# Pacing of the Pool engine's result gathers, and the schedule of the combine steps

A Trainium2 kernel in raw Bass, reviewed for correctness before it was run.

## The reference

~~~python
import numpy as np
import jax
import jax.numpy as jnp
def _softmax(x, axis=-1):
    return jax.nn.softmax(x, axis=axis)
def _gelu(x):
    return jax.nn.gelu(x, approximate=True)
def _silu(x):
    return jax.nn.silu(x)
def _sigmoid(x):
    return jax.nn.sigmoid(x)
def _layernorm(x, axis=-1, eps=1e-05):
    m = jnp.mean(x, axis=axis, keepdims=True)
    v = jnp.var(x, axis=axis, keepdims=True)
    return (x - m) / jnp.sqrt(v + eps)
def _scatter_add(tgt, idx, src, axis=0):
    return tgt.at[idx].add(src)
def _segment_sum(src, seg, n):
    return jax.ops.segment_sum(src, seg, n)
kernel_name = 'mk_vit_tower_d1_tok_img256_r4_9300f0'
def setup_inputs(seed: int=0):
    np.random.seed(seed)
    _w = jnp.asarray
    def _rec_inputs():
        import jax
        import jax.numpy as jnp
        _rk = jax.random.key(seed)
        x = 7.22013e-05 + 1.00017 * jax.random.normal(jax.random.fold_in(_rk, 1), (4, 1, 1024, 64), jnp.float32)
        return x
    x = _rec_inputs()
    def _L0_tok_setup():
        import jax, jax.numpy as jnp
        import numpy as np
        T, D_IN, D_INT, D_OUT, B = (1024, 64, 64, 64, 8)
        key = jax.random.key(seed)
        ks = jax.random.split(key, 12)
        s_in = 1.0 / np.sqrt(D_IN)
        s_int = 1.0 / np.sqrt(D_INT)
        return {'x_batched': jax.random.normal(ks[0], (B, 1, T, D_IN), dtype=jnp.float32), 'd_gamma_batched': jax.random.uniform(ks[1], (T, T), dtype=jnp.float32), 'Wq': jax.random.uniform(ks[2], (D_IN, D_INT), jnp.float32, -s_in, s_in), 'bq': jax.random.uniform(ks[3], (D_INT,), jnp.float32, -s_in, s_in), 'Wk': jax.random.uniform(ks[4], (D_IN, D_INT), jnp.float32, -s_in, s_in), 'bk': jax.random.uniform(ks[5], (D_INT,), jnp.float32, -s_in, s_in), 'Wv': jax.random.uniform(ks[6], (D_IN, D_INT), jnp.float32, -s_in, s_in), 'bv': jax.random.uniform(ks[7], (D_INT,), jnp.float32, -s_in, s_in), 'Wo': jax.random.uniform(ks[8], (D_INT, D_OUT), jnp.float32, -s_int, s_int), 'bo': jax.random.uniform(ks[9], (D_OUT,), jnp.float32, -s_int, s_int), 'prelu_a': jnp.float32(0.25)}
    _L0_tok_all = _L0_tok_setup()
    _L0_tok_in = {k: v for k, v in _L0_tok_all.items() if k in ('d_gamma_batched', 'Wq', 'bq', 'Wk', 'bk', 'Wv', 'bv', 'Wo', 'bo', 'prelu_a')}
    del _L0_tok_all
    def _L0_attn_setup():
        import jax, jax.numpy as jnp
        import numpy as np
        from jax import lax
        def _scan_combine(c1, c2):
            a1, b1 = c1
            a2, b2 = c2
            return (a1 * a2, a2 * b1 + b2)
        key = jax.random.key(seed)
        ks = jax.random.split(key, 6)
        B, L, Cin, N, Cout = (4, 1024, 64, 128, 64)
        s = 0.02
        return {'x': jax.random.normal(ks[0], (B, L, Cin), dtype=jnp.float32), 'Wx': jax.random.normal(ks[1], (Cin, N), dtype=jnp.float32) * s, 'bx': jnp.zeros((N,), dtype=jnp.float32), 'Wbc': jax.random.normal(ks[2], (Cin, 2 * N), dtype=jnp.float32) * s, 'bbc': jnp.zeros((2 * N,), dtype=jnp.float32), 'Wd': jax.random.normal(ks[3], (Cin, N), dtype=jnp.float32) * s, 'bd': jnp.zeros((N,), dtype=jnp.float32), 'Wy': jax.random.normal(ks[4], (N, Cout), dtype=jnp.float32) * s, 'by': jnp.zeros((Cout,), dtype=jnp.float32)}
    _L0_attn_all = _L0_attn_setup()
    _L0_attn_in = {k: v for k, v in _L0_attn_all.items() if k in ('Wx', 'bx', 'Wbc', 'bbc', 'Wd', 'bd', 'Wy', 'by')}
    del _L0_attn_all
    def _L0_ffn_setup():
        import jax, jax.numpy as jnp
        import numpy as np
        D_MODEL = 64
        N_EXPERTS = 16
        HIDDEN = 128
        SCALE = 0.02
        key = jax.random.key(seed)
        ks = jax.random.split(key, 5)
        x = jax.random.normal(ks[0], (4, 2048, D_MODEL), dtype=jnp.float32)
        gate_w = jax.random.normal(ks[1], (D_MODEL, N_EXPERTS), dtype=jnp.float32) * SCALE
        gate_b = jnp.zeros((N_EXPERTS,), dtype=jnp.float32)
        w1 = jax.random.normal(ks[2], (N_EXPERTS, D_MODEL, HIDDEN), dtype=jnp.float32) * SCALE
        w2 = jax.random.normal(ks[3], (N_EXPERTS, D_MODEL, HIDDEN), dtype=jnp.float32) * SCALE
        w3 = jax.random.normal(ks[4], (N_EXPERTS, HIDDEN, D_MODEL), dtype=jnp.float32) * SCALE
        return {'x': x, 'gate_w': gate_w, 'gate_b': gate_b, 'w1': w1, 'w2': w2, 'w3': w3}
    _L0_ffn_all = _L0_ffn_setup()
    _L0_ffn_in = {k: v for k, v in _L0_ffn_all.items() if k in ('gate_w', 'gate_b', 'w1', 'w2', 'w3')}
    del _L0_ffn_all
    return {'x': x, 'L0_tok_d_gamma_batched': _L0_tok_in['d_gamma_batched'], 'L0_tok_Wq': _L0_tok_in['Wq'], 'L0_tok_bq': _L0_tok_in['bq'], 'L0_tok_Wk': _L0_tok_in['Wk'], 'L0_tok_bk': _L0_tok_in['bk'], 'L0_tok_Wv': _L0_tok_in['Wv'], 'L0_tok_bv': _L0_tok_in['bv'], 'L0_tok_Wo': _L0_tok_in['Wo'], 'L0_tok_bo': _L0_tok_in['bo'], 'L0_tok_prelu_a': _L0_tok_in['prelu_a'], 'L0_attn_Wx': _L0_attn_in['Wx'], 'L0_attn_bx': _L0_attn_in['bx'], 'L0_attn_Wbc': _L0_attn_in['Wbc'], 'L0_attn_bbc': _L0_attn_in['bbc'], 'L0_attn_Wd': _L0_attn_in['Wd'], 'L0_attn_bd': _L0_attn_in['bd'], 'L0_attn_Wy': _L0_attn_in['Wy'], 'L0_attn_by': _L0_attn_in['by'], 'L0_ffn_gate_w': _L0_ffn_in['gate_w'], 'L0_ffn_gate_b': _L0_ffn_in['gate_b'], 'L0_ffn_w1': _L0_ffn_in['w1'], 'L0_ffn_w2': _L0_ffn_in['w2'], 'L0_ffn_w3': _L0_ffn_in['w3']}
def reference(x, L0_tok_d_gamma_batched, L0_tok_Wq, L0_tok_bq, L0_tok_Wk, L0_tok_bk, L0_tok_Wv, L0_tok_bv, L0_tok_Wo, L0_tok_bo, L0_tok_prelu_a, L0_attn_Wx, L0_attn_bx, L0_attn_Wbc, L0_attn_bbc, L0_attn_Wd, L0_attn_bd, L0_attn_Wy, L0_attn_by, L0_ffn_gate_w, L0_ffn_gate_b, L0_ffn_w1, L0_ffn_w2, L0_ffn_w3):
    import jax
    import jax.numpy as jnp
    def _L0_tok_ref(x_batched, d_gamma_batched, Wq, bq, Wk, bk, Wv, bv, Wo, bo, prelu_a):
        import jax, jax.numpy as jnp
        import numpy as np
        T, D_IN, D_INT, D_OUT, B = (1024, 64, 64, 64, 8)
        x = x_batched.reshape(x_batched.shape[0], T, D_IN)
        q = x @ Wq + bq
        k = x @ Wk + bk
        v = x @ Wv + bv
        scores = jnp.einsum('btd,bsd->bts', q, k)
        retained = jnp.einsum('bts,bsd->btd', d_gamma_batched * scores, v)
        y = retained @ Wo + bo
        out = jnp.where(y >= 0, y, prelu_a * y)
        return out
    def _L0_attn_ref(x, Wx, bx, Wbc, bbc, Wd, bd, Wy, by):
        import jax, jax.numpy as jnp
        import numpy as np
        from jax import lax
        def _scan_combine(c1, c2):
            a1, b1 = c1
            a2, b2 = c2
            return (a1 * a2, a2 * b1 + b2)
        x_proj = x @ Wx + bx
        BC = x @ Wbc + bbc
        delta = x @ Wd + bd
        Bm, C = jnp.split(BC, 2, axis=-1)
        A_bar = jnp.exp(-jax.nn.softplus(delta))
        B_bar = (1.0 - A_bar) * Bm
        u = B_bar * x_proj
        _, h = lax.associative_scan(_scan_combine, (A_bar, u), axis=1)
        y = C * h
        return y @ Wy + by
    def _L0_ffn_ref(x, gate_w, gate_b, w1, w2, w3):
        import jax, jax.numpy as jnp
        import numpy as np
        D_MODEL = 64
        N_EXPERTS = 16
        HIDDEN = 128
        SCALE = 0.02
        n_experts = w1.shape[0]
        logits = jnp.einsum('bsd,de->bse', x, gate_w) + gate_b
        probs = jax.nn.softmax(logits, axis=-1)
        top_probs, top_idx = jax.lax.top_k(probs, 2)
        top_probs = top_probs / jnp.sum(top_probs, axis=-1, keepdims=True)
        dispatch = jnp.sum(jax.nn.one_hot(top_idx, n_experts, dtype=x.dtype) * top_probs[..., None], axis=-2)
        h1 = jnp.einsum('bsd,edh->bseh', x, w1)
        h2 = jnp.einsum('bsd,edh->bseh', x, w2)
        hidden = jax.nn.silu(h1) * h2
        expert_out = jnp.einsum('bseh,eho->bseo', hidden, w3)
        return jnp.einsum('bseo,bse->bso', expert_out, dispatch)
    h = _L0_tok_ref(x, L0_tok_d_gamma_batched, L0_tok_Wq, L0_tok_bq, L0_tok_Wk, L0_tok_bk, L0_tok_Wv, L0_tok_bv, L0_tok_Wo, L0_tok_bo, L0_tok_prelu_a)
    h = h + _L0_attn_ref(_layernorm(h, axis=-1), L0_attn_Wx, L0_attn_bx, L0_attn_Wbc, L0_attn_bbc, L0_attn_Wd, L0_attn_bd, L0_attn_Wy, L0_attn_by)
    h = h + _L0_ffn_ref(_layernorm(h, axis=-1), L0_ffn_gate_w, L0_ffn_gate_b, L0_ffn_w1, L0_ffn_w2, L0_ffn_w3)
    return h
_drawn_inputs = setup_inputs
def setup_inputs(seed=0):
    import zlib
    import numpy as np
    out = dict(_drawn_inputs(seed))
    spreads = {'L0_attn_bx': (0.0, 0.8),
     'L0_attn_bbc': (0.0, 0.8),
     'L0_attn_bd': (0.0, 2.0),
     'L0_attn_by': (0.0, 2.0),
     'L0_ffn_gate_b': (0.0, 2.0)}
    factors = {'L0_tok_bo': 42.662,
     'L0_attn_Wx': 8.0,
     'L0_attn_Wbc': 8.0,
     'L0_attn_Wd': 8.0,
     'L0_attn_Wy': 8.0,
     'L0_ffn_gate_w': 8.0,
     'L0_ffn_w1': 8.0,
     'L0_ffn_w2': 8.0,
     'L0_ffn_w3': 8.0}
    for name, (base, spread) in spreads.items():
        noise = np.random.default_rng([zlib.crc32(name.encode()), seed]).standard_normal(out[name].shape)
        drawn = base * np.exp(spread * noise) if base else spread * noise
        out[name] = jnp.asarray(drawn.astype(out[name].dtype))
    for name, factor in factors.items():
        out[name] = (out[name] * factor).astype(out[name].dtype)
    return out
~~~

## The kernel before

This version passed the check below.

Parts that the change does not touch are left out, as marked.

~~~python
from contextlib import ExitStack
import concourse.bass as bass
from concourse import mybir
F32 = mybir.dt.float32
BF16 = mybir.dt.bfloat16
I32 = mybir.dt.int32
ALU = mybir.AluOpType
ACT = mybir.ActivationFunctionType
AX_X = mybir.AxisListType.X
PE_ENGINE = mybir.EngineType.PE
SP_ENGINE = mybir.EngineType.SP
P = 128
NB, T, D = 4, 1024, 64
CH = 128
NE, HID = 16, 128
HALVES, UNITS = 2, 4
LAST = UNITS - 1
BH = NB // HALVES
CW = T // 2
JT = T // P
UT = BH * CW // P
TT = UT // BH
STEPS = JT
ALL_STEPS = UNITS * STEPS
DENSE_UNIT = 3
ROUTED_UNITS = (0, 1, 2)
PARTS = len(ROUTED_UNITS)
GB = 4
PAIRS = GB // 2
OWN = NE
OWN_GROUPS = OWN // GB
SHARED = 2 * UT
GROUPS = (OWN + SHARED) // GB
ROUTED = PARTS * GROUPS
def part_of(u):
    return ROUTED_UNITS.index(u)
def part_and_group(n):
    return divmod(n, GROUPS)
SHARED_NO = {n: i for i, n in enumerate(n for n in range(ROUTED) if part_and_group(n)[1] >= OWN_GROUPS)}
SHARED_AT = {i: n for n, i in SHARED_NO.items()}
DENSE = 2 * NE
ALL_GROUPS = ROUTED + DENSE
ALL_PAIRS = ALL_GROUPS // 2
EPS = 1e-5
LAST_TILES = 4
COMBINES = UT // LAST_TILES
D0, X0, B0, C0, SSMCOLS = 0, 128, 256, 384, 512
BK, BQ, BX, BB, BC, BD, PRELU, BO, BY, NVEC = 0, 1, 2, 3, 4, 5, 6, 7, 8, 9
NEG_A, NEG_BO, HALF_BD, NDER = 0, 1, 2, 3
VW, VB, VO, VCOLS = 0, 128, 256, 320
CG = P + 2 * NE
BEAT = {
    "relu": (1, 1), "sq1": (2, 2), "std1": (2, 4), "tanh_table": (6, 4), "turned": (4, 4), "tanh": (14, 6),
    "keep": (15, 11), "half": (21, 21), "sqrt_table": (14, 15), "sq2": (18, 18), "std2": (18, 18), "h": (20, 21),
    "center1": (2, 2), "turn": (5, 6), "d": (7, 7), "x": (8, 8), "b": (10, 12), "c": (12, 14), "out": (15, 16),
    "center2": (16, 17), "turn_h": (20, 19), "count": (24, 21), "owner_row": (27, 14), "prelu": (0, 0),
    "var1": (0, 3), "scale1": (5, 4), "xs": (9, 10), "bx": (11, 12), "scan0": (12, 14), "scan1": (12, 15),
    "read": (13, 15), "residual": (14, 15), "var2": (17, 18), "scale2": (18, 18), "rows2": (18, 1), "rows2_late": (20, 1),
    "logits": (19, 18), "mark0": (19, 19), "one0": (22, 19), "mark1": (22, 20), "one1": (22, 21), "place": (25, 24),
    "slots": (25, 24), "spread": (25, 27), "owners": (30, 35), "weights": (24, 22), "dispatch": (4, 22),
}
ROUTING = ("count", "owner_row", "place", "slots", "spread", "owners")
DENSE_WORK = ("dispatch",)
MIX_LAG = 1
MIX_BUFS = 3
PV_LAG = 3
UB = 2 * STEPS
BEATS = UNITS * UB - 2 + PV_LAG + max(last for _, last in BEAT.values()) + 1
FIRST_PROJ_BEAT = 2
PROJ1_BEATS = {5: "V", 7: "K0", 8: "Q0", 9: "K1", 10: "Q1"}
GATE_W_BEAT = 12
SLOT_BUFS = 3
ACT_BUFS = 4
WEIGHTS_AFTER = (-2, -2, -2, -2, 3, 3, 3, 6, 7, 7, 8, 8)
GIVEN_AFTER = 10
SPREAD_AFTER = {11: (0, 1, 2, 3, 4, 5, 6, 7)}
WEIGHS = {9: 3, 10: 3, 11: 3, 12: 2, 13: 2, 14: 2, 15: 1}
X_PAIR = 4
GIVEN_PAIRS = (5, 6)
FFN_BEAT = 62
FFN_RATES = (4, 0, 0, 1, 3, 0, 0, 0, 1, 0, 1, 0, 0, 1, 1, 2, 0, 1, 1, 1, 1, 2, 4, 0, 3, 0, 1)
POOL_ORDER = ("s0", "s1", "s2", "g0", "g1", "g2")
PIECES = 4
WEIGHT_BUFS = 8
RES_BUFS = 4
GIVEN_LOADS = 8
LEAD = 2
DENSE_RUNS = (0, 0, 0, 32)
FIRST_TURN = 18
def items():
    order, e = [], 0
    for r, n in enumerate(DENSE_RUNS):
        order += [("dense", k) for k in range(e, e + n)]
        e += n
        if r < PARTS:
            order += [("routed", g) for g in range(r * GROUPS, (r + 1) * GROUPS)]
    return order
ITEMS = items()
ROUTED_POS = [ITEMS.index(("routed", g)) for g in range(ROUTED)]
DENSE_POS = [ITEMS.index(("dense", k)) for k in range(DENSE)]
COMBINE_AFTER = (16, 17, 18, 20, 22, 25)
WARM = 30
def unit_end(u):
    return UB * (u + 1) - 2 + PV_LAG
def due(name, m):
    units = ROUTED_UNITS if name in ROUTING else (DENSE_UNIT,) if name in DENSE_WORK else range(UNITS)
    return [u for u in units if m - unit_end(u) == BEAT[name][u == LAST]]
def scores_at(m):
    step = m // 2 if m % 4 == 2 else (m + 1) // 2
    return [step] if m % 4 in (2, 3) and 0 < step < ALL_STEPS else []
def pv_at(m):
    step = 2 * (m // 4 - 1) + m % 4
    return [step] if m % 4 < 2 and 0 <= step < ALL_STEPS else []
def piece_at(n):
    return n // PIECES - LEAD, n % PIECES
def expert_pieces_at(m):
    k = m - FFN_BEAT
    if not 0 <= k < len(FFN_RATES):
        return []
    first = sum(FFN_RATES[:k])
    return [piece_at(i) for i in range(first, first + FFN_RATES[k])]
def routed_pair(i):
    kind, g = ITEMS[2 * i] if 0 <= i < ALL_PAIRS else ("", 0)
    return g // 2 if kind == "routed" else None
END_AT = tuple(DENSE_POS[(c + 1) * NE - 1] // 2 + 1 for c in range(2))
TURN_AT = (max(END_AT[0] + 1, FIRST_TURN), END_AT[1])
ADD_AT = (TURN_AT[0] + 1, TURN_AT[1])
EARLY_PIECES = sum(len(expert_pieces_at(m)) for m in range(BEATS))
def out_order():
    order = []
    routed = [(u, m) for u in ROUTED_UNITS for m in range(COMBINES)]
    for n in range(ALL_PAIRS + 2):
        order += [part for part, at in zip(routed, COMBINE_AFTER) if at == n]
        if n in ADD_AT:
            order.append((DENSE_UNIT, ADD_AT.index(n)))
    return order
OUT_ORDER = out_order()
def build_layer(nc, xT, dgT, wqk, vecs, wssm, wgate, rows, wvo, wy, w12, w3, out):
    with ExitStack() as ctx:
        def sb(name, shape, dt=F32):
            return ctx.enter_context(nc.sbuf_tensor(name, shape, dt))
        def sem(name):
            return ctx.enter_context(nc.semaphore(name))
        slots_dram = [nc.dram_tensor(f"slots{r}", [GROUPS * GB * P, D], F32).ap() for r in range(PARTS)]
        given_dram = nc.dram_tensor("given", [BH, NE, CW], F32).ap()
        results_dram = [nc.dram_tensor(f"results{r}", [GROUPS * GB * P, D], F32).ap() for r in range(PARTS)]
        xs = sb("xs", [P, HALVES, T])
        kq = sb("kq", [P, HALVES, 2, T])
        dg = sb("dg", [P, 2, JT, CW])
        v = sb("v", [P, HALVES, JT, BH, D])
        mixed = sb("mixed", [P, MIX_BUFS, BH, CW])
        hT = sb("hT", [P, 2, CW])
        squares = sb("squares", [P, UT, D])
        n1 = sb("n1", [P, UT, D])
        n2 = sb("n2", [P, 2, TT, CG])
        nT = sb("nT", [P, CW])
        relu_neg = nT
        stats = sb("stats", [P, 2, 3, UT])
        tnh = sb("tnh", [P, BH, CW])
        keep = sb("keep", [P, BH, CW])
        drive = sb("drive", [P, BH, CW])
        read = tnh
        state = sb("state", [P, BH, 2, CW])
        h = sb("h", [P, UNITS, UT, D])
        wqk_sb = sb("wqk_sb", [P, 2 * P])
        wssm_sb = sb("wssm_sb", [P, SSMCOLS])
        wgate_sb = sb("wgate_sb", [P, 2 * NE])
        cg = sb("cg", [P, CG])
        center_m, gate_w = cg[:, 0:P], cg[:, P:CG]
        wv = sb("wv", [P, P])
        wy_sb = sb("wy_sb", [P, D])
        vec = sb("vec", [P, NVEC])
        der = sb("der", [P, NDER])
        row = sb("row", [P, NE])
        row_v = sb("row_v", [P, D])
        w12_sb = sb("w12_sb", [P, NE, 2 * HID])
        w12_shared = sb("w12_shared", [P, WEIGHT_BUFS, PAIRS, 2 * HID])
        w3_sb = sb("w3_sb", [P, NE * D])
        wvo_sb = mixed[0:D, 1, 1, 0:VCOLS]
        eps = sb("eps", [P, 1])
        ones_f = sb("ones_f", [P, 1])
        spare = sb("spare", [P, 4 * UNITS])
        ident = sb("ident", [P, P])
        before = sb("before", [P, P], BF16)
        ones = sb("ones", [P, P], BF16)
        rank_of = sb("rank_of", [P, NE])
        ones16 = sb("ones16", [P, NE])
        block_at = sb("block_at", [SHARED, NE])
        iota_i = sb("iota_i", [P, NE], I32)
        zeros = sb("zeros", [P, 256])
        logits = sb("logits", [P, UT, NE])
        best = sb("best", [P, 2, UT])
        top = sb("top", [P, 2, UT, NE])
        mark = sb("mark", [P, UT, NE])
        found = sb("found", [P, 2, UT, NE])
        slot = sb("slot", [P, UT, NE])
        r_b = sb("r_b", [P, 2, UT])
        chosen = sb("chosen", [P, UT + 1, NE], BF16)
        n_int = sb("n_int", [P, NE], I32)
        first_slot = sb("first_slot", [P, NE])
        slot_f = sb("slot_f", [P, 2, UT])
        slot_i = sb("slot_i", [P, PARTS, 2, UT], I32)
        is_past = sb("is_past", [SHARED, NE])
        owner_col = sb("owner_col", [SHARED, 1])
        owner_i = sb("owner_i", [1, PARTS * SHARED], I32)
        diff = sb("diff", [P, UNITS, UT])
        half_tanh = sb("half_tanh", [P, UNITS, UT])
        weight = sb("weight", [P, UNITS, UT, 2])
        slots = sb("slots", [P, SLOT_BUFS, 2 * GB, D])
        slots_t = sb("slots_t", [P, 2, 2 * PAIRS, P])
        silu = sb("silu", [P, 2, 2, PAIRS * P])
        act = sb("act", [P, ACT_BUFS, 2, PAIRS * P])
        res = xs[:, :, :].rearrange("p h (n d) -> p h n d", d=D).rearrange("p h (c n) d -> p (h c) n d", c=RES_BUFS // HALVES)
        back_v = sb("back_v", [P, PARTS, UT, 2, D])
        nT2 = sb("nT2", [P, CW])
        dispatch = sb("dispatch", [P, 2, UT, NE])
        given_t = mixed[0:NE, 0]
        sum_t = sb("sum_t", [P, 2, CW // 2])
        weighed = dg[:, :, :, :].rearrange("p a j t -> p (a j) t")
        ring = ctx.enter_context(nc.psum_tensor("ring", [P, 4, CW], F32))
        acc = ctx.enter_context(nc.psum_tensor("acc", [P, CW], F32))
        side = ctx.enter_context(nc.psum_tensor("side", [P, 2, CW], F32))
        turn = ctx.enter_context(nc.psum_tensor("turn", [P, CW], F32))
        ld_wqk, ld_vec, ld_wvo, ld_small, ld_w3 = (sem(f"ld_{n}") for n in ("wqk", "vec", "wvo", "small", "w3"))
        ld_w12 = sem("ld_w12")
        ld_shared = [sem(f"ld_shared{i}") for i in range(WEIGHT_BUFS)]
        ld_x = [[sem(f"ld_x{hh}{c}") for c in range(2)] for hh in range(HALVES)]
        ld_dg = [sem(f"ld_dg{i}") for i in range(8)]
        zeroed = sem("zeroed")
        consts_pool, consts, der_done = sem("consts_pool"), sem("consts"), sem("der_done")
        wvo_done, wv_done = sem("wvo_done"), sem("wv_done")
        cg_done, gate_w_done = sem("cg_done"), sem("gate_w_done")
        kq_proj, kq_done, v_proj, v_done = sem("kq_proj"), sem("kq_done"), sem("v_proj"), sem("v_done")
        scores_done, mixed_done, pv_done = sem("scores_done"), sem("mixed_done"), sem("pv_done")
        relu_done, prelu_done = sem("relu_done"), sem("prelu_done")
        cen_done = [sem("cen1"), sem("cen2")]
        squared = [sem("squared1"), sem("squared2")]
        var_done = [sem("var1"), sem("var2")]
        std_done = [sem("std1"), sem("std2")]
        norm_done = [sem("norm1"), sem("norm2")]
        turned, nT_done = sem("turned"), sem("nT_done")
        d_done, x_done, b_done, c_done = sem("d_done"), sem("x_done"), sem("b_done"), sem("c_done")
        tanh_done, sig_done, keep_done = sem("tanh_done"), sem("sig_done"), sem("keep_done")
        xs_done, bx_done, scan_done, read_done = sem("xs_done"), sem("bx_done"), sem("scan_done"), sem("read_done")
        wy_done, hT2_done = sem("wy_done"), sem("hT2_done")
        logits_done = sem("logits_done")
        h2_done, h_done = sem("h2_done"), sem("h_done")
        chosen_done, count_done, count_read = sem("chosen_done"), sem("count_done"), sem("count_read")
        slot_done, owner_done = sem("slot_done"), sem("owner_done")
        spread_done, owner_row = sem("spread_done"), sem("owner_row")
        diff_done, half_done = sem("diff_done"), sem("half_done")
        raw_taken, scale_done = sem("raw_taken"), sem("scale_done")
        scattered = [sem(f"scattered{i}") for i in range(PARTS)]
        ld_slots = [sem(f"ld_slots{i}") for i in range(SLOT_BUFS)]
        sturned, sin_done = sem("sturned"), sem("sin_done")
        hid_done, silu_done, act_done = sem("hid_done"), sem("silu_done"), sem("act_done")
        res_done, res_read = sem("res_done"), sem("res_read")
        stored = [sem(f"stored{i}") for i in range(RES_BUFS)]
        gathered = [sem(f"gathered{i}") for i in range(PARTS * COMBINES)]
        x_turned, nT2_done = sem("x_turned"), sem("nT2_done")
        dispatch_done, given_turned, given_done = sem("dispatch_done"), sem("given_turned"), sem("given_done")
# ... lines 262 to 286 left out
        def owner_bank(u):
            return turn[0:1, CW - SHARED:CW]
        def own_expert(block):
            return NE - 1 - block
        def hidden_banks(n):
            return ring[:, 2 * (n % 2):2 * (n % 2) + 2, :]
        def tiles(bank):
            return bank.rearrange("p (i d) -> p i d", d=D)
        def rows2(u):
            return n2[:, u % 2, :, 0:P]
        def row2(u, i):
            return n2[:, u % 2, i // BH, i % BH * D:(i % BH + 1) * D]
        def raw_logits(u):
            return n2[:, u % 2, :, P:CG].rearrange("p t (b e) -> p t b e", b=BH)
        KQ_ORDER = ("K0", "Q0", "K1", "Q1")
        def kq_bank(hh, name):
            if hh == 0:
                return side[:, 0 if name[0] == "K" else 1, :]
            return {"K0": turn[:, :], "Q0": side[:, 0, :], "K1": side[:, 1, :], "Q1": turn[:, :]}[name]
        def v_bank(hh, c):
            return (turn[:, :], acc[:, :])[c] if hh == 0 else side[:, c, :]
        def kq_part(hh, name):
            c = int(name[1])
            return kq[:, hh, 0 if name[0] == "K" else 1, c * CW:(c + 1) * CW]
        @block.sync
        def _(sp):
            def load_x(hh, c):
                sp.dma_start(xs[:, hh, c * CW:(c + 1) * CW],
                             xT[hh * BH:(hh + 1) * BH, :, c * CW:(c + 1) * CW].rearrange("b d t -> (b d) t")
                             ).then_inc(ld_x[hh][c], 16)
            def load_dg(th, jj):
                sp.dma_start(dg[:, th, 2 * jj:2 * jj + 2, :],
                             dgT[2 * jj * P:(2 * jj + 2) * P, th * CW:(th + 1) * CW]
                             .rearrange("(a p) t -> p a t", p=P)).then_inc(ld_dg[4 * th + jj], 16)
            sp.dma_start(wqk_sb[:, :], wqk).then_inc(ld_wqk, 16)
            load_x(0, 0)
            load_dg(0, 0)
            load_x(0, 1)
            for jj in range(1, 4):
                load_dg(0, jj)
            load_x(1, 0)
            load_x(1, 1)
            sp.dma_start(wgate_sb[:, :], wgate).then_inc(ld_small, 16)
            sp.dma_start(wssm_sb[:, :], wssm).then_inc(ld_small, 16)
            sp.dma_start(row[:, :], rows).then_inc(ld_small, 16)
            sp.dma_start(wy_sb[:, :], wy).then_inc(ld_small, 16)
            for jj in range(4):
                load_dg(1, jj)
            sp.wait_ge(consts, 1)
            for r in range(PARTS):
                flat = slots_dram[r].rearrange("(p z c) e -> p z (c e)", p=P, c=256 // D)
                sp.dma_start(flat, zeros[:, :].unsqueeze(1).broadcast_to([P, flat.shape[1], 256])).then_inc(zeroed, 16)
            for r in (0, D):
                sp.dma_start(w12_sb[r:r + D, :, :], w12.rearrange("(e d) c -> d e c", d=D)).then_inc(ld_w12, 16)
            sp.dma_start(w3_sb[:, :], w3).then_inc(ld_w3, 16)
            def store_given():
                sp.wait_ge(given_done, BH)
                for b in range(BH):
                    sp.dma_start(given_dram[b], given_t[:, b, :]).then_inc(given_stored, 16)
            def spread_given(i):
                sp.wait_ge(given_stored, 16 * BH)
                sp.wait_ge(mixed_done, ALL_STEPS)
                e = slice(i * NE // GIVEN_LOADS, (i + 1) * NE // GIVEN_LOADS)
                for b in range(BH):
                    sp.dma_start(weighed[rows_b(b), e, :],
                                 given_dram[b, e, :].unsqueeze(0).broadcast_to([D, NE // GIVEN_LOADS, CW])).then_inc(ld_given[i], 16)
            def load_slots(i):
                r, g = part_and_group(2 * i)
                if g == 0:
                    sp.wait_ge(scattered[r], 16 * 2 * UT)
                if i >= SLOT_BUFS:
                    sp.wait_ge(sturned, i - SLOT_BUFS + 1)
                sp.dma_start(slots[:, i % SLOT_BUFS, :, :],
                             slots_dram[r][g * GB * P:(g + 2) * GB * P, :]
                             .rearrange("(n p) c -> p n c", p=P)).then_inc(ld_slots[i % SLOT_BUFS], 16)
            def load_weights(k):
                r, g = part_and_group(SHARED_AT[k])
                if g == OWN_GROUPS:
                    sp.wait_ge(owner_done, r + 1)
                _, owner = nc.values_load_multi_w_load_instructions(
                    owner_i[0:1, k * GB:(k + 1) * GB], engines=[SP_ENGINE], min_val=0, max_val=NE - 1,
                    skip_runtime_bounds_check_because="the owner of a block is at most NE - 1")
                if k >= WEIGHT_BUFS:
                    sp.wait_ge(hid_done, ROUTED_POS[SHARED_AT[k - WEIGHT_BUFS]] + 1)
                for j in range(GB):
                    sp.dma_start(w12_shared[rows_b(j % 2), k % WEIGHT_BUFS, j // 2, :],
                                 w12[bass.ds(owner[j] * D, D), :]).then_inc(ld_shared[k % WEIGHT_BUFS], 16)
            for k in range(len(SHARED_NO)):
                if WEIGHTS_AFTER[k] < 0:
                    load_weights(k)
            for n in range(ROUTED // 2):
                load_slots(n)
                if n == GIVEN_AFTER:
                    store_given()
                for i in SPREAD_AFTER.get(n, ()):
                    spread_given(i)
                for k in range(len(SHARED_NO)):
                    if WEIGHTS_AFTER[k] == n:
                        load_weights(k)
            def out_tiles(u, i0, n_tiles, b):
                hh, c = unit_of(u)
                t0, nt = c * TT + i0 // BH, n_tiles // BH
                sp.dma_start(
                    out[hh * BH + b, t0 * P:(t0 + nt) * P, :].rearrange("(t p) d -> p t d", p=P),
                    h[:, u, i0:i0 + n_tiles, :].rearrange("p (t b) d -> p t b d", b=BH)[:, :, b, :]).then_inc(out_done, 16)
            done = 0
            for u, m in OUT_ORDER:
                if u == DENSE_UNIT:
                    sp.wait_ge(summed, m + 1)
                else:
                    done += 1
                    sp.wait_ge(combined, done)
                for b in range(BH):
                    out_tiles(u, m * LAST_TILES, LAST_TILES, b)
            sp.wait_ge(out_done, 16 * BH * len(OUT_ORDER))
        @block.gpsimd
        def _(pool):
            n = [0]
            def link(ins):
                n[0] += 1
                ins.then_inc(consts_pool, 1)
                pool.wait_ge(consts_pool, n[0])
            link(pool.memset(ones_f[:, :], 1.0))
            link(pool.memset(ones[:, :], 1.0))
            link(pool.memset(wv[:, :], 0.0))
            link(pool.memset(zeros[:, :], 0.0))
            link(pool.memset(ident[:, :], 0.0))
            link(pool.affine_select(out=ident[:, :], in_=ident[:, :], compare_op=ALU.not_equal, fill=1.0,
                                    base=0, pattern=[[-1, P]], channel_multiplier=1))
            link(pool.memset(center_m[:, :], 0.0))
            link(pool.memset(center_m[0:D, 0:D], -1.0 / D))
            link(pool.memset(center_m[D:P, D:P], -1.0 / D))
            link(pool.tensor_tensor(center_m[:, :], center_m[:, :], ident[:, :], ALU.add))
            link(pool.affine_select(out=before[:, :], in_=ones[:, :], compare_op=ALU.is_gt, fill=0.0,
                                    base=0, pattern=[[1, P]], channel_multiplier=-1))
            link(pool.memset(eps[:, :], EPS))
            link(pool.memset(ones16[:, :], 1.0))
            link(pool.memset(first_slot[:, :], 0.0))
            link(pool.memset(chosen[:, UT, :], 0.0))
            link(pool.iota(iota_i[:, :], [[-1, NE]], NE, 0))
            link(pool.tensor_copy(rank_of[:, :], iota_i[:, :]))
            link(pool.iota(iota_i[:, :], [[P, NE]], 0, P))
            pool.tensor_copy(block_at[:, :], iota_i[0:SHARED, :]).then_inc(consts, 1)
            def scatter(u):
                r = part_of(u)
                pool.wait_ge(zeroed, 16 * PARTS)
                pool.wait_ge(norm_done[1], u + 1)
                pool.wait_ge(slot_done, r + 1)
                for i in range(UT):
                    if i == UT // 2:
                        pool.wait_ge(scattered[r], 16 * UT)
                    for k in range(2):
                        pool.indirect_dma_start(
                            out=slots_dram[r], out_offset=bass.IndirectOffsetOnAxis(ap=slot_i[:, r, k, i:i + 1], axis=0),
                            in_=row2(u, i), in_offset=None).then_inc(scattered[r], 16)
            def gather(u):
                r = part_of(u)
                for i in range(RES_BUFS):
                    pool.wait_ge(stored[i], 16 * ((r + 1) * GROUPS // 2 // RES_BUFS))
                for i in range(UT):
                    if i == UT // 2:
                        pool.wait_ge(gathered[r * COMBINES], 16 * UT)
                    for k in range(2):
                        pool.indirect_dma_start(
                            out=back_v[:, r, i, k, :], out_offset=None, in_=results_dram[r],
                            in_offset=bass.IndirectOffsetOnAxis(ap=slot_i[:, r, k, i:i + 1], axis=0)
                        ).then_inc(gathered[r * COMBINES + i // LAST_TILES], 16)
            for name in POOL_ORDER:
                u = int(name[1])
                if name[0] == "s":
                    scatter(u)
                else:
                    gather(u)
        @block.scalar
        def _(s):
            def take_kq(hh, name):
                n = 4 * hh + KQ_ORDER.index(name)
                s.wait_ge(kq_proj, n + 1)
                col = BK if name[0] == "K" else BQ
                s.activation(kq_part(hh, name), kq_bank(hh, name), ACT.Identity, bias=vec[:, col:col + 1]).then_inc(kq_done, 1)
            def relus(u):
                s.wait_ge(pv_done, (u + 1) * STEPS)
                if u >= 1:
                    s.wait_ge(c_done, u)
                if u >= 2:
                    s.wait_ge(h2_done, u - 1)
                s.activation(hT[:, u % 2, :], acc[:, :], ACT.Relu, bias=vec[:, BO:BO + 1]).then_inc(relu_done, 1)
                s.activation(relu_neg[:, :], acc[:, :], ACT.Relu, scale=-1.0, bias=der[:, NEG_BO:NEG_BO + 1]).then_inc(relu_done, 1)
            def norm_squares(which, u):
                s.wait_ge(cen_done[which], u + 1)
                if which == 0 and u >= 1:
                    s.wait_ge(var_done[1], u)
                if which == 1:
                    s.wait_ge(var_done[0], u + 1)
                if which == 1:
                    s.wait_ge(raw_taken, u + 1)
                if u == LAST:
                    rows_ = rows2(u) if which else turn[:, :].rearrange("p (t c) -> p t c", c=P)
                    s.activation(squares[:, :, :].rearrange("p (t b) d -> p t (b d)", b=BH), rows_, ACT.Square).then_inc(squared[which], 1)
                    return
                for i in range(UT):
                    row_i = row2(u, i) if which else turn[:, i * D:(i + 1) * D]
                    last = s.activation(squares[:, i, :], row_i, ACT.Square, accum_out=stats[:, which, 0, i:i + 1])
                last.then_inc(var_done[which], 1)
            def take_raw(u):
                s.wait_ge(cen_done[1], u + 1)
                if u >= 2:
                    s.wait_ge(scattered[part_of(u - 2)], 16 * 2 * UT)
                s.activation(n2[:, u % 2].rearrange("p (k t) c -> p k t c", k=2), cg_tiles(), ACT.Copy).then_inc(raw_taken, 1)
            def norm_std(which, u):
                s.wait_ge(var_done[which], u + 1)
                s.activation(stats[:, which, 1, :], stats[:, which, 0, :], ACT.Sqrt, scale=1.0 / D,
                             bias=eps[:, 0:1]).then_inc(std_done[which], 1)
            def scale_rows(u):
                s.wait_ge(scale_done, u + 1)
                s.wait_ge(raw_taken, u + 1)
                for i in range(UT):
                    last = s.activation(row2(u, i), row2(u, i), ACT.Copy, scale=stats[:, 1, 2, i:i + 1])
                last.then_inc(norm_done[1], 1)
            def load_table(u, n, func):
                s.activation(spare[:, 4 * u + n:4 * u + n + 1], eps[:, :], func)
            def take_turned(u):
                s.wait_ge(turned, u + 1)
                s.activation(nT[:, :], turn[:, :], ACT.Copy).then_inc(nT_done, 1)
            def take_d(u):
                s.wait_ge(d_done, u + 1)
                if u >= 1:
                    s.wait_ge(wy_done, u)
                    s.wait_ge(scan_done, 2 * u)
                s.activation(tnh[:, :, :], side[:, :, :], ACT.Tanh, scale=0.5, bias=der[:, HALF_BD:HALF_BD + 1]).then_inc(tanh_done, 1)
                s.wait_ge(tanh_done, u + 1)
                s.activation(drive[:, :, :], tnh[:, :, :], ACT.Copy, scale=0.5, bias=0.5).then_inc(sig_done, 1)
            def take_keep(u):
                s.activation(keep[:, :, :], tnh[:, :, :], ACT.Copy, scale=-0.5, bias=0.5).then_inc(keep_done, 1)
            def take_h(u):
                s.wait_ge(h2_done, u + 1)
                s.activation(h[:, u].rearrange("p i d -> p (i d)"), side[:, 1, :], ACT.Copy).then_inc(h_done, 1)
            def take_x(u):
                s.wait_ge(x_turned, 1)
                s.activation(nT2[:, :], x_bank, ACT.Copy).then_inc(nT2_done, 1)
            def take_given(b):
                s.wait_ge(given_turned, b + 1)
                s.activation(given_t[:, b, :], given_bank(b), ACT.Copy).then_inc(given_done, 1)
            def take_sum(c):
                s.wait_ge(res_done, DENSE_POS[(c + 1) * NE - 1] + 1)
                s.activation(sum_t[:, c, :], sum_bank, ACT.Copy).then_inc(sum_done, 1)
            def half_tanhs(u):
                s.wait_ge(diff_done, u + 1)
                s.activation(half_tanh[:, u], diff[:, u], ACT.Tanh, scale=0.5).then_inc(half_done, 1)
            def take_slots(i):
                s.wait_ge(sturned, i + 1)
                if i >= 2:
                    s.wait_ge(hid_done, ROUTED_POS[2 * (i - 2) + 1] + 1)
                s.activation(slots_t[:, i % 2].rearrange("p n c -> p (n c)"), slots_bank(i), ACT.Copy).then_inc(sin_done, 1)
            def silus(n):
                s.wait_ge(hid_done, n + 1)
                if n >= 2:
                    s.wait_ge(act_done, n - 1)
                s.activation(silu[:, n % 2], hidden_banks(n)[:, :, 0:PAIRS * P], ACT.Silu).then_inc(silu_done, 1)
            def take_result(i):
                s.wait_ge(res_done, ROUTED_POS[2 * i + 1] + 1)
                if i >= RES_BUFS:
                    s.wait_ge(stored[i % RES_BUFS], 16 * (i // RES_BUFS))
                s.activation(res[:, i % RES_BUFS].rearrange("p n d -> p (n d)"), result_bank, ACT.Copy).then_inc(res_read, 1)
                r, g = part_and_group(2 * i)
                s.wait_ge(res_read, i + 1)
                s.dma_start(results_dram[r][g * GB * P:(g + 2) * GB * P, :]
                            .rearrange("(n p) d -> p n d", p=P), res[:, i % RES_BUFS]).then_inc(stored[i % RES_BUFS], 16)
            def expert_piece(i, piece):
                if piece == 0 and routed_pair(i + 1) is not None:
                    take_slots(routed_pair(i + 1))
                if piece in (1, 2) and 0 <= i < ALL_PAIRS:
                    silus(2 * i + piece - 1)
                if piece == 1 and i == X_PAIR:
                    take_x(DENSE_UNIT)
                if piece == 1 and i in GIVEN_PAIRS:
                    take_given(GIVEN_PAIRS.index(i))
                if piece == 3:
                    if routed_pair(i - 1) is not None:
                        take_result(routed_pair(i - 1))
                    if i in END_AT:
                        take_sum(END_AT.index(i))
            s.dma_start(vec[:, :], vecs).then_inc(ld_vec, 16)
            s.dma_start(wvo_sb, wvo).then_inc(ld_wvo, 16)
            s.wait_ge(consts_pool, 1)
            s.activation(spare[:, 0:1], ones_f[:, :], ACT.Tanh)
            s.wait_ge(ld_vec, 16)
            s.wait_ge(der_done, 1)
            for name in KQ_ORDER:
                take_kq(0, name)
            s.wait_ge(consts, 1)
            for m in range(BEATS):
                if m in PROJ1_BEATS and PROJ1_BEATS[m] != "V":
                    take_kq(1, PROJ1_BEATS[m])
                for u in due("h", m):
                    take_h(u)
                for u in due("sq2", m):
                    take_raw(u)
                    norm_squares(1, u)
                for u in due("std2", m):
                    norm_std(1, u)
                for u in due("relu", m):
                    relus(u)
                    if u == 0:
                        load_table(u, 1, ACT.Sqrt)
                for u in due("sq1", m):
                    norm_squares(0, u)
                for u in due("std1", m):
                    norm_std(0, u)
                for u in due("rows2", m):
                    if u < LAST - 1:
                        scale_rows(u)
                for u in due("rows2_late", m):
                    if u == LAST - 1:
                        scale_rows(u)
                for u in due("tanh_table", m):
                    load_table(u, 2, ACT.Silu if u == LAST else ACT.Tanh)
                for u in due("turned", m):
                    take_turned(u)
                for u in due("tanh", m):
                    take_d(u)
                for u in due("half", m):
# ... lines 609 to 939 left out
        def _(dve):
# ... lines 941 to 1092 left out
            def expert_piece(i, piece):
# ... lines 1094 to 1100 left out
                if piece == 1:
                    for c, at in enumerate(COMBINE_AFTER):
                        if at == i:
                            combine(*divmod(c, COMBINES))
                if piece == 3 and i in ADD_AT:
                    add_sum(ADD_AT.index(i))
            def combine(r, m):
                u = ROUTED_UNITS[r]
                i = slice(m * LAST_TILES, (m + 1) * LAST_TILES)
                dve.wait_ge(gathered[r * COMBINES + m], 16 * 2 * LAST_TILES)
                dve.wait_ge(h_done, u + 1)
                got = back_v[:, r, i]
# ... lines 1113 to 1182 left out
def kernel(**inputs):
# ... lines 1184 to 1212 left out
    args = [nc.dram_tensor(k, m.shape, mybir.dt.from_np(m.dtype), kind="ExternalInput").ap() for k, m in arrays.items()]
    out = nc.dram_tensor("out", (NB, T, D), F32, kind="ExternalOutput").ap()
# ... lines 1215 to 1218 left out
~~~

## The change

The gather of expert results used to stop half way until all eight of its first indirect DMAs had landed. Now each tile of the second half waits only until two more DMAs of the first half have finished, so a sliding window of about eight DMAs stays in flight and the queue never drains. The last three combine steps move to later expert pairs, so that the Vector engine reaches them when their rows have arrived. The arithmetic and the results are meant to stay the same.

~~~diff
--- before.py
+++ after.py
@@ -97,9 +97,9 @@
     return order
 ITEMS = items()
 ROUTED_POS = [ITEMS.index(("routed", g)) for g in range(ROUTED)]
 DENSE_POS = [ITEMS.index(("dense", k)) for k in range(DENSE)]
-COMBINE_AFTER = (16, 17, 18, 20, 22, 25)
+COMBINE_AFTER = (16, 17, 18, 21, 24, 26)
 WARM = 30
 def unit_end(u):
     return UB * (u + 1) - 2 + PV_LAG
 def due(name, m):
@@ -443,10 +443,10 @@
                 r = part_of(u)
                 for i in range(RES_BUFS):
                     pool.wait_ge(stored[i], 16 * ((r + 1) * GROUPS // 2 // RES_BUFS))
                 for i in range(UT):
-                    if i == UT // 2:
-                        pool.wait_ge(gathered[r * COMBINES], 16 * UT)
+                    if i >= UT // 2:
+                        pool.wait_ge(gathered[r * COMBINES], 32 * (i - UT // 2 + 1))
                     for k in range(2):
                         pool.indirect_dma_start(
                             out=back_v[:, r, i, k, :], out_offset=None, in_=results_dram[r],
                             in_offset=bass.IndirectOffsetOnAxis(ap=slot_i[:, r, k, i:i + 1], axis=0)
~~~

## The check

The check is the build for the chip, then a run in the instruction-level simulator with its race detector on. The run must end, and the outputs must be finite and agree with the reference within bounds. The ways it can end:

A. it passes
B. a data race: two accesses to the same memory (SBUF, PSUM or DRAM) that nothing orders, a PSUM bank conflict among them
C. a semaphore race: a wait that different increments can meet, or an increment or clear that is not ordered with a wait and can change what the wait sees
D. deadlock or hang: instructions wait on each other for ever, whether the build finds the cycle, the simulator stops, or the run times out
E. NaN or inf turns up in an output or on the way
F. wrong values: finite, but they differ from the reference by more than the check allows
G. a read of memory that was never written or still holds another tile's data, or an access out of bounds
H. the build refuses the kernel: no space, an operand or instruction that the hardware rules do not allow, or a check of the builder such as low-precision accumulation
I. the chip stops the program with an error

## The review, before the run

**Sizes.** UT = 8, LAST_TILES = 4, COMBINES = 2, PARTS = 3, GROUPS = 8 and ALL_PAIRS = 28. A gather issues 16 indirect DMAs. Tiles 0–3 put 8 × 16 = 128 on `gathered[2r]`, and tiles 4–7 put 128 on `gathered[2r+1]`.

**`gathered[2r]`, the new waits.** The old code waited once, at i = 4, for `16 * UT` = 128. Exactly eight DMAs had then been issued on that semaphore, so only the completion of all eight could meet the wait.

The new line is `pool.wait_ge(gathered[r * COMBINES], 32 * (i - UT // 2 + 1))`. It waits for 32, 64, 96 and 128 at i = 4, 5, 6 and 7. All eight increments of 16 are already in flight at the first of these, and nothing makes them complete in issue order.

The value 32 can come from DMAs 0 and 1, from any other two, or from parts of several. The Trainium skill's DMA page says each of up to 16 engines posts its own share, that two DMAs in flight on one semaphore can fill each other's count, and that a shared queue does not order completions. The waits for 64 and 96 are equally ambiguous; only 128 is determined.

As a throttle the count is sound: at most 6 DMAs are outstanding before the next 2 are issued, so the gather's own window stays at 8. No data is read on the strength of the partial values. A detector that checks semaphores as such need not care about that, because the wait does not identify which increments precede it.

**How the rest of the kernel treats this.** `ld_dg` is eight semaphores and `ld_x` four, although one queue issues all those loads. `ld_slots`, `stored` and `ld_shared` have one semaphore per buffer. `scatter` waits for `16 * UT` after exactly eight DMAs. `zeroed`, `given_stored` and `out_done` are waited on at their full totals. In the code shown, the new waits are the only ones that take part of a set of DMAs already in flight.

**`back_v`.** The gather writes each (r, i, k) slice once. `combine` reads tiles of part r, half m after `gathered[r * COMBINES + m]` reaches `16 * 2 * LAST_TILES` = 128, which is the full total. The data order is intact.

**`results_dram`.** The `stored[i]` waits are unchanged. The next store on a given `stored` semaphore follows the ACT wait `16 * (i // RES_BUFS)`, so those counts are determined.

**`slot_i`.** It is written before `slot_done`, and Pool waits on that in `scatter` before any gather. Unchanged.

**Deadlock.** The new thresholds never exceed 128, and all the increments they need are issued before the first wait. Pool cannot block itself.

**COMBINE_AFTER.** END_AT = (20, 28), TURN_AT = (21, 28) and ADD_AT = (22, 28). The old order was (0,0), (0,1), (1,0), (1,1), (2,0), (3,0), (2,1), (3,1). The new one is (0,0), (0,1), (1,0), (1,1), (3,0), (2,0), (2,1), (3,1).

`OUT_ORDER` and the DVE calls read the same tuple. `combined` is counted over routed parts only and `summed` over dense ones, so the swap of (2,0) and (3,0) keeps both counts right. Every value is below 28, so each combine still runs. Scratch shared by `combine` and `add_sum` lies in omitted lines, which leaves a small residue of doubt.

**Shapes, PSUM, numerics.** No operand, bank, dtype or formula changes. The gather touches SBUF and DRAM only.

**Least trust:** the partial waits on `gathered[r * COMBINES]`. The version passes only if the detector treats DMAs of one Pool queue as completing in order.

Chances: A 24%, B 3%, C 68%, D 2%, E 0.5%, F 1%, G 0.5%, H 0.5%, I 0.5%.

Forecast: C

## The result

The version failed with a semaphore race.

~~~text
SemaphoreRace: Pool (I-838) waits for semaphore $199 gathered0 >= 32, which can be met by Pool (I-814) (incremented it to 16), Pool (I-817) (incremented it to 32) and also by Pool (I-832) (incremented it to 112), Pool (I-835) (incremented it to 128): on hardware the wait may pass after either.
~~~

## The repair

A later version passed the same check. Against the failing version:

~~~diff
--- before.py
+++ after.py
@@ -438,20 +438,20 @@
                     for k in range(2):
                         pool.indirect_dma_start(
                             out=slots_dram[r], out_offset=bass.IndirectOffsetOnAxis(ap=slot_i[:, r, k, i:i + 1], axis=0),
                             in_=row2(u, i), in_offset=None).then_inc(scattered[r], 16)
             def gather(u):
                 r = part_of(u)
                 for i in range(RES_BUFS):
                     pool.wait_ge(stored[i], 16 * ((r + 1) * GROUPS // 2 // RES_BUFS))
                 for i in range(UT):
-                    if i >= UT // 2:
-                        pool.wait_ge(gathered[r * COMBINES], 32 * (i - UT // 2 + 1))
+                    if i == UT - 2:
+                        pool.wait_ge(gathered[r * COMBINES], 16 * UT)
                     for k in range(2):
                         pool.indirect_dma_start(
                             out=back_v[:, r, i, k, :], out_offset=None, in_=results_dram[r],
                             in_offset=bass.IndirectOffsetOnAxis(ap=slot_i[:, r, k, i:i + 1], axis=0)
                         ).then_inc(gathered[r * COMBINES + i // LAST_TILES], 16)
             for name in POOL_ORDER:
                 u = int(name[1])
                 if name[0] == "s":
                     scatter(u)
~~~

## Why

The fault is in `gather`, in the pair of lines `if i >= UT // 2:` and `pool.wait_ge(gathered[r * COMBINES], 32 * (i - UT // 2 + 1))`.

UT is 8, LAST_TILES is 4 and COMBINES is 2. The DMAs increment `gathered[r * COMBINES + i // LAST_TILES]` by 16. Tiles 0 to 3, with two values of k each, therefore put eight increments, 128 in all, on `gathered[r * COMBINES]`. Tiles 4 to 7 go to the other semaphore.

All eight DMAs are issued before Pool reaches trip i = 4, and no wait stands between them. The wait on that trip has the threshold 32 * (4 - 4 + 1) = 32.

The tool's message fits this count. `gathered0` is the semaphore of r = 0. I-814 raises it to 16 and I-817 to 32, while I-832 raises it to 112 and I-835 to 128. These are the first two and the last two of eight, counted in issue order, and I-838 is the wait for 32.

Nothing orders the completion of the eight. If I-832 and I-835 finish first, they supply 32 while I-814 and I-817 are still in flight. The wait does not say which DMAs it stands for, and the tool calls that a race.

By the same arithmetic the waits for 64 and 96 are open too, as are the same trips for r = 1 and r = 2. The message printed names only the first. The wait for 128 at i = 7 is determined, since it needs every increment.

The repair replaces the pair by `if i == UT - 2:` and `pool.wait_ge(gathered[r * COMBINES], 16 * UT)`. The threshold is now 128, the whole of what that semaphore ever receives, and all eight increments are issued before trip 6. Only the completion of all eight can meet it. The ambiguity is removed, not hidden.

The threshold is what cures. The version before the change waited for the same 128 at `i == UT // 2` and passed, so trip 6 is not needed for correctness of the semaphore. The later place lets tiles 4 and 5 be issued first: up to 12 DMAs of one gather can be in flight, against 8 in the version before.

The new `COMBINE_AFTER = (16, 17, 18, 21, 24, 26)` is not touched by the repair. That version passed with it, so it had no part in the failure.

The runs do not settle whether the throttle is needed at all, since `combine` has its own wait for the full count. They also say nothing of which of these paces is faster.

## On a chip

By the code shown, probably only the checker objects. The wait could pass early on a chip, but no read relies on it: `combine` waits for `16 * 2 * LAST_TILES` = 128 before it reads `back_v`, so the harm would be a looser limit on DMAs in flight. Nothing shown tells how many the Pool queue can hold, so a fault from the looser limit is neither shown nor excluded.

## The review in hindsight

The review forecast C, named the line and gave the mechanism of the message. The deciding step was to count eight increments of 16 in flight before the wait for 32, and to note that "nothing makes them complete in issue order". It then refused to let the absence of a dependent read excuse the wait.

One step is wrong: "As a throttle the count is sound: at most 6 DMAs are outstanding before the next 2 are issued". The review had just written that 32 can come from "parts of several". The Trainium skill's page on DMA bandwidth and descriptors says each engine posts its own share. Eight DMAs with 4 of 16 shares each also give 32, with none complete. The window can then grow to 10, 12 and 14 before the wait for 128 closes it, so the partial waits do not bound it at 8. This did not affect the forecast.

Its residue of doubt about the reordered combine steps is closed by the repaired version, which kept that tuple and passed.

## What to carry to other kernels

When a wait is split into smaller steps, count how many increments on that semaphore are already issued when each wait is reached. A threshold below that total is ambiguous for DMAs in flight together, even on one queue and even if the wait is only there for pacing. Check that the threshold is the full total of what any engine can have issued on that semaphore by then, or that every later increment on it is issued only after a wait for the counted ones (as with `stored` here), or that each group that must be told apart has its own semaphore, waited on at that group's full total. A partial count also need not bound how many DMAs are outstanding, because it may be made of shares from all of them.
